# A change to a kernel

A Trainium2 kernel in raw Bass. Each change is traced through the code before it is run; then its result is given, and at the end why.

## The inputs

From the reference program:

~~~python
kernel_name = 'mk_adaln_d1_jaxref_r4_a8c630'
_drawn_inputs = setup_inputs
def setup_inputs(seed: int=0):
    np.random.seed(seed)
    _w = jnp.asarray
    def _L0_attn_setup():
        import jax, jax.numpy as jnp
        import numpy as np
        B, S, DIM = (2, 512, 256)
        H, DH = (16, 64)
        WIN = 128
        key = jax.random.key(seed)
        k1, k2, k3 = jax.random.split(key, 3)
        x = jax.random.normal(k1, (B, S, DIM), dtype=jnp.float32)
        Wqkv = jax.random.normal(k2, (DIM, 3 * H * DH), dtype=jnp.float32) * DIM ** (-0.5)
        Wout = jax.random.normal(k3, (H * DH, DIM), dtype=jnp.float32) * (H * DH) ** (-0.5)
        return {'x': x, 'Wqkv': Wqkv, 'Wout': Wout}
    _L0_attn_in = _L0_attn_setup()
    def _L0_ffn_setup():
        import math
        import jax, jax.numpy as jnp
        import numpy as np
        B, L, D, FF, E, K = (4, 512, 256, 1024, 8, 2)
        CAPACITY_FACTOR = 1.25
        T = B * L
        CAP = math.ceil(CAPACITY_FACTOR * T * K / E)
        key = jax.random.key(seed)
        ks = jax.random.split(key, 7)
        return {'h': jax.random.normal(ks[0], (B, L, D), dtype=jnp.float32), 'gate_w': 0.02 * jax.random.normal(ks[1], (E, D), dtype=jnp.float32), 'gate_b': jnp.zeros((E,), dtype=jnp.float32), 'W1': 0.02 * jax.random.normal(ks[2], (E, D, FF), dtype=jnp.float32), 'b1': jnp.zeros((E, FF), dtype=jnp.float32), 'W2': 0.02 * jax.random.normal(ks[3], (E, FF, D), dtype=jnp.float32), 'b2': jnp.zeros((E, D), dtype=jnp.float32)}
    _L0_ffn_in = _L0_ffn_setup()
    _L0_c = _w((lambda *s: np.random.randn(*s).astype(np.float32) * 0.05)(2, 256))
    _L0_wmod = _w((lambda *s: np.random.randn(*s).astype(np.float32) * 0.05)(256, 6 * 256) * 256 ** (-0.5))
    _d = {'L0_attn_x': _L0_attn_in['x'], 'L0_attn_Wqkv': _L0_attn_in['Wqkv'], 'L0_attn_Wout': _L0_attn_in['Wout'], 'L0_ffn_gate_w': _L0_ffn_in['gate_w'], 'L0_ffn_gate_b': _L0_ffn_in['gate_b'], 'L0_ffn_W1': _L0_ffn_in['W1'], 'L0_ffn_b1': _L0_ffn_in['b1'], 'L0_ffn_W2': _L0_ffn_in['W2'], 'L0_ffn_b2': _L0_ffn_in['b2'], 'L0_c': _L0_c, 'L0_wmod': _L0_wmod}
    _x0 = _d['L0_attn_x']
    _d['L0_attn_x'] = jax.random.normal(jax.random.fold_in(jax.random.key(seed), 1), (2, 2048, 256), dtype=_x0.dtype)
    del _x0
    return _d
def setup_inputs(seed=0):
    import zlib
    import numpy as np
    out = dict(_drawn_inputs(seed))
    spreads = {'L0_ffn_gate_b': (0.0, 0.8), 'L0_ffn_b1': (0.0, 0.8), 'L0_ffn_b2': (0.0, 0.8)}
    factors = {'L0_ffn_gate_w': 5.811, 'L0_ffn_W1': 7.522, 'L0_ffn_W2': 6.024}
    for name, (base, spread) in spreads.items():
        noise = np.random.default_rng([zlib.crc32(name.encode()), seed]).standard_normal(out[name].shape)
        drawn = base * np.exp(spread * noise) if base else spread * noise
        out[name] = jnp.asarray(drawn.astype(out[name].dtype))
    for name, factor in factors.items():
        out[name] = (out[name] * factor).astype(out[name].dtype)
    return out
~~~

## The kernel

This version passes the check below. Parts that the changes do not touch are left out, as marked.

~~~python
from contextlib import ExitStack
import concourse.bass as bass
from concourse import mybir
ALU = mybir.AluOpType
ACT = mybir.ActivationFunctionType
AX = mybir.AxisListType
F32 = mybir.dt.float32
F16 = mybir.dt.float16
BF16 = mybir.dt.bfloat16
I32 = mybir.dt.int32
U32 = mybir.dt.uint32
U16 = mybir.dt.uint16
W_SCALE = 64.0
SPLIT_PRODUCTS = ((0, 0), (0, 1), (1, 0))
MASKED = -3.0e38
P = 128
D = 256
KD = D // P
H, DH = 16, 64
PAIRS = H // 2
HALF = P // 2
QUADRANTS = ((0, 0), (1, 1), (0, 1), (1, 0))
INNER = H * DH
CHUNK = 512
TILES = CHUNK // P
FF, E, K = 1024, 8, 2
FT = FF // P
# ... lines 28 to 33 left out
def build(nc, x_in, wqkv_in, wout_in, gate_w, gate_b, w1_in, b1_in, w2_in, b2_in, c_in, wmod_in, out):
    B, S, _ = x_in.shape
    T = B * S
    NT = T // P
    NC = T // CHUNK
    CPB = S // CHUNK
    CAP = 640
    SLOTS = E * K * CAP
    ST = K * CAP // P
    NPART = ((0, 512), (512, 512), (1024, 256))
    FAR = 100000.0
    x_rows = x_in.rearrange("b s d -> (b s) d")
    out_rows = out.rearrange("b s d -> (b s) d")
    w1v = w1_in.rearrange("e (k p) n -> e p k n", p=P)
    w2v = w2_in.rearrange("e (f p) n -> e p f n", p=P)
# ... lines 49 to 54 stand in the diff
        def alloc(stack):
            return lambda name, shape, dt: stack.enter_context(nc.sbuf_tensor(name, shape, dt))
        def sem(name):
            return whole.enter_context(nc.semaphore(name))
        keep_sb = alloc(whole)
        modrow = keep_sb("modrow", [P, B, 4, D], F32)
        b1T = keep_sb("b1T", [P, E, FT], F32)
# ... lines 62 to 75 stand in the diff
                eng.wait_ge(consts, 2)
            for s, v in ready:
                eng.wait_ge(s, v)
        def load_expert(sp, dst, e):
            sp.dma_start(dst[:, 0, :].rearrange("p (k n) -> p k n", k=KD),
                         w1v[bass.ds(e, 1)].rearrange("e p k n -> (e p) k n")).then_inc(w_loaded, 16)
            sp.dma_start(dst[:, 1, :].rearrange("p (f n) -> p f n", f=FT),
# ... lines 83 to 87 left out
        with attn_stack:
            sb = alloc(attn_stack)
            ps = lambda name, shape, dt: attn_stack.enter_context(nc.psum_tensor(name, shape, dt))
            wqkv = big[:].rearrange("p (a b c) -> p a b c", a=KD, b=2)
            x = sb("x", [P, NT, D], F32)
            wout = sb("wout", [P, PAIRS, 2, D], F16)
            hT = sb("hT", [P, 2, KD, 2, CHUNK], F16)
# ... lines 95 to 98 left out
            prob = sb("prob", [P, 2, TILES, P], F32)
            probT = sb("probT", [P, 2, TILES, P], F32)
            probT_split = sb("probT_split", [P, 2, TILES, 2, P], F32)
            xn = sb("xn", [P, TILES, D], F32)
            h32 = sb("h32", [P, KD, CHUNK], F32)
            h2 = sb("h2", [P, TILES, D], F32)
            packed = sb("packed", [P, TILES, ROW], F16)
            token_no = sb("token_no", [P, NT], F32)
            h2T = sb("h2T", [P, 2, KD, CHUNK], F16)
            gated = sb("gated", [P, 2, D], F32)
            empty_row = sb("empty_row", [P, ROW], F16)
            identf = sb("identf", [P, P], F32)
            onesf = sb("onesf", [P, P], F32)
            ones16 = sb("ones16", [P, P], F16)
            above16 = sb("above16", [P, P], F16)
            above = sb("above", [P, P], F32)
            first_row = sb("first_row", [P, P], BF16)
# ... lines 116 to 122 stand in the diff
            gbB = sb("gbB", [P, E], F32)
            expert_no = sb("expert_no", [P, E], F32)
            choice_base = sb("choice_base", [P, TILES, K], F32)
            half_neg = sb("half_neg", [P, TILES], F32)
# ... lines 127 to 129 left out
            stats = [sb(f"stats{i}", [P, TILES, 6], F32) for i in range(2)]
            meanvar = [sb(f"meanvar{i}", [P, TILES, 2], F32) for i in range(2)]
# ... lines 132 to 140 left out
            carry = sb("carry", [P, K, E], F32)
            pos = sb("pos", [P, TILES, K], F32)
            posc = sb("posc", [P, TILES, K], F32)
            slot = sb("slot", [P, TILES, K], F32)
            drop = sb("drop", [P, TILES, K], F32)
            send = sb("send", [P, TILES, K], U32)
            score = [ps(f"score{i}", [P, TILES, 2 * P], F32) for i in range(2)]
            pt = ps("pt", [P, TILES, P], F32)
            pv = ps("pv", [P, CHUNK], F32)
            gen = [ps(f"gen{i}", [P, 512], F32) for i in range(2)]
# ... lines 151 to 162 stand in the diff
                for s in range(TILES):
                    op = dve.bn_stats(st[:, s, :], x[:, tile0 + s, :])
                op.then_inc(stat_sem, 1)
                stand_ge(dve, (stat_sem, n))
                for s in range(TILES):
                    op = dve.bn_aggr(mv[:, s, :], st[:, s, :])
                op.then_inc(mv_sem, 1)
            def norm_rows(dve, tile0, dst, mv, rs, rs_sem, xn_sem, n):
                dve.wait_ge(rs_sem, n)
                for s in range(TILES):
                    op = dve.tensor_scalar(dst[:, s, :], x[:, tile0 + s, :], mv[:, s, 0:1], rs[:, 1, s:s + 1],
                                           ALU.subtract, ALU.mult)
                op.then_inc(xn_sem, 1)
            def reciprocal_std(pool, mv, rs, mv_sem, var_sem, rs_sem, n):
                stand_ge(pool, (mv_sem, n))
# ... lines 178 to 299 stand in the diff
            LAG = 4
# ... lines 301 to 307 stand in the diff
                v_tiles = {12: 0, 13: 1, 14: 2, 16: 3}
                return [("qk"[i % 2], (i - LAG) // 2)] + ([("v", 0, v_tiles[i])] if i in v_tiles else [])
            def chunk_groups(first, last):
                names = []
                for i in STEPS:
                    if not first:
# ... lines 314 to 335 left out
            gen_full = [sem(f"gen_full{i}") for i in range(2)]
            gen_free = [sem(f"gen_free{i}") for i in range(2)]
            (scores_done, merged, maxed, exp_done, rinv_ready, norm_ready, pt_done,
             probT_ready, cur_ready, prev_ready, pv_done, attn_hi, attn_lo, k_halo, v_halo) = (sem(n) for n in (
                 "scores_done", "merged", "maxed", "exp_done", "rinv_ready", "norm_ready", "pt_done", "probT_ready", "cur_ready", "prev_ready", "pv_done", "attn_hi", "attn_lo",
                 "k_halo", "v_halo"))
            x2_ready, r_stat, r_mv, r_var, r_rstd, r_xn, r_scaled, r_h2, r_pack_hi, r_pack = (
                sem(n) for n in ("x2_ready", "r_stat", "r_mv", "r_var", "r_rstd", "r_xn", "r_scaled",
                                 "r_h2", "r_pack_hi", "r_pack"))
            r_soft, r_exp, r_count, r_send, sent = (sem(n) for n in ("r_soft", "r_exp", "r_count", "r_send", "sent"))
            def batch(c):
                return c // CPB
            def rows_seen(eng, c):
                if isinstance(c, int) and c == NC:
                    eng.wait_ge(sent, 16 * TILES * K * (NC - 1))
                else:
                    eng.wait_ge(prev_ready, H * c + 2)
            def route_scale(eng, c):
                eng.wait_ge(r_xn, c)
                eng.tensor_tensor(h2[:], h2[:], modrow[:, batch(c - 1), 2:3, :].to_broadcast([P, TILES, D]), ALU.mult).then_inc(r_scaled, 1)
            def route_shift(eng, c):
                eng.wait_ge(r_scaled, c)
                eng.tensor_tensor(h2[:], h2[:], modrow[:, batch(c - 1), 1:2, :].to_broadcast([P, TILES, D]), ALU.add).then_inc(r_h2, 1)
# ... lines 359 to 367 stand in the diff
                    xt = out_rows.rearrange("(c t p) d -> c p t d", p=P, t=TILES)
                    for c in range(NC):
                        if c == NC - 1:
                            load_expert(sp, w32, 0)
                        sp.wait_ge(x2_ready, 2 * (c + 1))
                        sp.dma_start(xt[c], x[:, c * TILES:(c + 1) * TILES, :]).then_inc(x2_sent, 16)
                    sp.wait_ge(x2_sent, 16 * NC)
                @block.tensor
                def _(pe):
# ... lines 377 to 380 left out
                    def ln_transposes(c, cn, label):
                        pe.wait_ge(ln_xn, cn + 1)
                        for kd in range(KD):
                            dst, full = claim(c, (label, kd))
                            for s in range(TILES):
                                mm = pe.transpose(dst[:, s * P:(s + 1) * P], xn[:, s, kd * P:(kd + 1) * P], identf[:])
                            mm.then_inc(full, 1)
                    def project_qk(c, name):
                        cn = c + 1
                        j = name[1]
# ... lines 391 to 396 stand in the diff
                            for kd in range(KD):
                                mm = pe.matmul(dst[:], wqkv[:, kd, a, col:col + P], hT[:, cn % 2, kd, b, :],
                                               start=(n == 0), stop=(n == 5))
                                n += 1
# ... lines 401 to 406 stand in the diff
                            for a, b in SPLIT_PRODUCTS:
                                for kd in range(KD):
                                    mm = pe.matmul(dst[:], hT[:, cn % 2, kd, a, s * P:(s + 1) * P],
                                                   wqkv[:, kd, b, 2 * INNER + half * 512:2 * INNER + (half + 1) * 512],
                                                   start=(n == 0), stop=(n == 5))
                                    n += 1
                            mm.then_inc(full, 1)
# ... lines 414 to 438 left out
                    def transposes(c, h):
# ... lines 440 to 444 left out
                        mm.then_inc(pt_done, 1)
                    def weighted_values(c, u):
                        n_unit, j, part = H * c + u, u // 2, u % 2
                        pe.wait_ge(prev_ready, n_unit + 1)
                        pe.wait_ge(cur_ready, n_unit + 1)
                        if part == 0:
                            at_least(pe, attn_lo, PAIRS * c + j)
                        if u % (H // 2) == 0:
                            half = u // (H // 2)
                            for s in range(TILES):
                                bank, before = group(c - 1, ("v", half, s))
                                pe.wait_ge(gen_free[bank], before + 1)
                        for hd in range(2):
                            r, h = DH * hd, 2 * j + hd
                            mm = pe.matmul(pv[r:r + DH, 2 * part * P:(2 * part + 2) * P], v[:, 2 * part + 1, h * DH:(h + 1) * DH],
                                           probT_split[:, part, 2 * hd:2 * hd + 2].rearrange("p a m q -> p (a m q)")[:, P:3 * P],
                                           start=True, stop=False, skip_group_check=True)
                        for i in range(2):
                            b = 2 * part + i
                            for hd in range(2):
                                r, h = DH * hd, 2 * j + hd
                                mm = pe.matmul(pv[r:r + DH, b * P:(b + 1) * P], v[:, b + i, h * DH:(h + 1) * DH],
                                               probT_split[:, part, 2 * hd + i, i, :], start=False, stop=True,
# ... lines 468 to 473 stand in the diff
                            for s in range(2):
                                t = 2 * p + s
                                n = 0
                                for j in range(PAIRS):
                                    for a, b in SPLIT_PRODUCTS:
                                        mm = pe.matmul(dst[:, s * D:(s + 1) * D], attn[:, j, a, t * P:(t + 1) * P],
                                                       wout[:, j, b, :], start=(n == 0), stop=(n == 3 * PAIRS - 1))
                                        n += 1
                            mm.then_inc(full, 1)
                    def route_transposes(c):
                        pe.wait_ge(r_pack, c)
                        for part in range(2):
# ... lines 486 to 491 left out
                            mm.then_inc(full, 1)
                    def route_logits(c):
# ... lines 494 to 504 left out
                        mm.then_inc(full, 1)
                    def route_counts(c):
                        pe.wait_ge(r_soft, 11 * c)
                        dst, full = claim(c, ("counts",))
                        KE = K * E
                        hot = onehot[:].rearrange("p s c e -> p s (c e)")
                        for s in range(TILES + 1):
                            last = min(s, TILES - 1)
                            for m in range(last + 1):
                                mm = pe.matmul(dst[:, s * KE:(s + 1) * KE], above16[:] if m == s else ones16[:], hot[:, m, :],
                                               start=(m == 0), stop=(m == last))
                        mm.then_inc(full, 1)
                    def chunk(c, first, last):
# ... lines 518 to 526 stand in the diff
                                route_logits(c)
                            if not first and i == 15:
# ... lines 529 to 531 left out
                            for name in [] if last else projections_at(i):
                                if name[0] == "v":
                                    project_v(c, 0, [name[2]])
                                else:
                                    project_qk(c, name)
# ... lines 537 to 547 stand in the diff
                            transposes(0, i - 2)
                        project_v(-1, i // 2, range(2 * (i % 2), 2 * (i % 2) + 2))
# ... lines 550 to 556 left out
                @block.scalar
                def _(act):
                    def ln_modulate(c, cn, label):
# ... lines 560 to 565 stand in the diff
                                           bias=modcol[:, kd, bass.ds(b, 1)], scale=modcol[:, 2 + kd, bass.ds(b, 1)])\
                               .then_inc(gen_free[bank], 1)
                    def projected(c, name):
                        cn = c + 1
                        bank, before = group(c, name)
# ... lines 571 to 576 stand in the diff
                            dst = k[:, name[1], P:]
                        act.activation(dst, gen[bank][:], ACT.Copy, scale=(DH ** -0.5 if name[0] == "q" else 1.0) / W_SCALE).then_inc(gen_free[bank], 1)
                    def values(c, name):
                        cn = c + 1
                        bank, before = group(c, name)
                        act.wait_ge(gen_full[bank], before + 1)
                        act.wait_ge(v_halo, 2 * cn + name[1] + 1)
                        act.activation(v[:, 1 + name[2], name[1] * 512:(name[1] + 1) * 512], gen[bank][:], ACT.Copy,
                                       scale=1 / W_SCALE).then_inc(gen_free[bank], 1)
                    def exponentials(c, h):
# ... lines 587 to 592 left out
                        mm.then_inc(exp_done, 1)
                    def copy_probT(c, h):
# ... lines 595 to 597 left out
                        act.activation(probT[:, h % 2], pt[:], ACT.Copy).then_inc(probT_ready, 1)
                    def attn_high(c, j):
# ... lines 600 to 602 left out
                        act.activation(attn[:, j, 0, :], pv[:], ACT.Copy).then_inc(attn_hi, 1)
# ... lines 604 to 613 left out
                    def route_exp(c):
                        act.wait_ge(r_soft, 11 * (c - 1) + 3)
                        act.activation(logit[:], logit[:], ACT.Exp).then_inc(r_exp, 1)
                    def chunk(c, first, last):
# ... lines 618 to 637 left out
                        if not last:
                            for s in range(TILES):
# ... lines 640 to 646 stand in the diff
                    for i in range(LAG):
                        if i >= 1:
# ... lines 649 to 661 left out
                def _(dve):
                    def clip(cn):
                        return cn % NC
                    def ln_first(cn):
                        norm_stats(dve, clip(cn) * TILES, stats[0], meanvar[0], ln_stat, ln_mv, cn + 1)
                    def ln_second(cn):
                        norm_rows(dve, clip(cn) * TILES, xn, meanvar[0], rstd[0], ln_rstd, ln_xn, cn + 1)
                    def ln_high(c, cn, label):
# ... lines 670 to 672 left out
                        dve.tensor_copy(hT[:, cn % 2, :, 0, :], h32[:]).then_inc(ln_hi, 1)
# ... lines 674 to 751 left out
                    def route_slots(c):
                        n = 8 * (c - 1)
                        KE = K * E
# ... lines 755 to 771 left out
                        dve.scalar_tensor_tensor(slot[:], topf[:], float(K * CAP), posc[:], ALU.mult, ALU.add).then_inc(r_count, 4)
                        dve.wait_ge(r_count, n + 8)
                        dve.tensor_tensor(send[:], slot[:], drop[:], ALU.add).then_inc(r_send, 1)
                    def chunk(c, first, last):
                        for i in STEPS:
# ... lines 777 to 792 left out
                            if not first and i == 8:
                                route_tokens(c)
                            if not first and i == 12:
                                route_top(c)
                            if i == 10 and not last:
                                ln_high(c, c + 2, "lnT")
                        attn_low(c, PAIRS - 1)
# ... lines 800 to 819 stand in the diff
                        if i == 1:
                            ln_second(2)
# ... lines 822 to 836 left out
                def _(pool):
                    def ln_rstd_of(cn):
                        reciprocal_std(pool, meanvar[0], rstd[0], ln_mv, ln_var, ln_rstd, cn + 1)
                    def ln_low(cn):
                        pool.wait_ge(ln_hi, cn + 1)
                        pool.tensor_tensor(hT[:, cn % 2, :, 1, :], h32[:], hT[:, cn % 2, :, 0, :], ALU.subtract).then_inc(ln_lo, 1)
# ... lines 843 to 861 left out
                    def chunk(c, first, last):
                        for i in STEPS:
# ... lines 864 to 875 left out
                            if not first and 16 <= i < 16 + TILES:
                                scatter(c, [i - 16])
                        if first:
                            pool.wait_ge(zero_sent, 16 * (SLOTS // P))
                        if not last:
                            ln_rstd_of(c + 3)
                        if not first and not last:
# ... lines 883 to 889 stand in the diff
                    split_keys(0, 0)
# ... lines 891 to 894 left out
                    reciprocal_std(pool, meanvar[1], rstd[1], r_mv, r_var, r_rstd, NC)
                    scatter(NC, range(TILES))
                    pool.wait_ge(sent, 16 * TILES * K * NC)
        ffn_stack = ExitStack()
        with ffn_stack:
            sb = alloc(ffn_stack)
            ps = lambda name, shape, dt: ffn_stack.enter_context(nc.psum_tensor(name, shape, dt))
# ... lines 902 to 939 left out
                def _(sp):
                    def load_weights(e):
                        if not isinstance(e, int) or e > 0:
                            sp.wait_ge(w_lo, 4 * e)
                        load_expert(sp, w32, e)
                    def load_rows(e, par):
                        if e > 1:
                            all_sent(sp, DG * (e - 1))
                        sp.dma_start(rows[:, par].bitcast(U16), rowv[bass.ds(e, 1)].rearrange("e p t d -> (e p) t d")).then_inc(rows_loaded[par], 16)
                    load_rows(0, 0)
                    sp.dma_start(b2B[:], b2_in.partition_broadcast(P)).then_inc(b2_loaded, 16)
                    def expert(e, par, last):
                        if not last:
                            load_weights(e + 1)
                            load_rows(e + 1, 1 - par)
                    for e in range(E):
                        expert(e, e % 2, e == E - 1)
# ... lines 957 to 1180 left out
~~~

## The check

Each version is built for the chip and then run in the instruction-level simulator with its race detector on. The run must end, and the outputs must be finite and agree with the reference within bounds. A version can fail by a data race, a semaphore race, a deadlock, NaN or inf, wrong values, a read of memory that it has not written, or a refusal by the build. The simulator fills memory that was never written with NaN and refuses most reads of bytes that still belong to an earlier tile. The race detector takes semaphore waits and drains, with what follows from them, as order. Queue order serves between TensorE's matmuls and transposes, except in the row-tile case below; on another engine it does not order a compute instruction's write after an earlier compute instruction's read, whatever the distance. It also counts as data races, when nothing orders them, two engines on one PSUM bank and 32-partition quadrant, reads included; two matmuls from different row tiles of one tiling mode into one bank and quadrant; and two Pool instructions in which different Q7 cores both read or both write the same 16 partitions, the cores being counted from each operand's start partition. A wait on an engine's compute instruction covers its earlier compute instructions. Most reads of SBUF or PSUM bytes last written under another tensor's name are refused, padding included.

## Change 1, to the kernel above

~~~diff
--- before.py
+++ after.py
@@ -49,6 +49,7 @@
     TOKEN = slice(2 * D, 2 * D + 2)
     GATES = slice(2 * D + 2, 2 * D + 2 + 2 * K)
     ROW = 2 * D + 2 + 2 * K
+    mod_dram = nc.dram_tensor("mod_rows", (B, 4, D), F32, kind="Internal").ap()
     xbuf = nc.dram_tensor("slot_inputs", (SLOTS, ROW), U16, kind="Internal").ap()
     whole = ExitStack()
     with whole:
@@ -62,14 +63,16 @@
         big = keep_sb("big", [P, KD * 2 * 3 * INNER], F16)
         w32 = big[:, 0:4 * KD * FF].bitcast(F32).rearrange("p (m n) -> p m n", m=2)
         ident16 = keep_sb("ident16", [P, P], F16)
-        x0_loaded, x_loaded, small_loaded, zero_sent, x2_sent = (
-            sem(n) for n in ("x0_loaded", "x_loaded", "small_loaded", "zero_sent", "x2_sent"))
+        x0_loaded, x1_loaded, x_loaded, zero_sent, x2_sent = (
+            sem(n) for n in ("x0_loaded", "x1_loaded", "x_loaded", "zero_sent", "x2_sent"))
+        c_loaded, mod_col_loaded, mod_row_loaded, gate_loaded, mod_stored, mod_spread = (
+            sem(n) for n in ("c_loaded", "mod_col_loaded", "mod_row_loaded", "gate_loaded", "mod_stored", "mod_spread"))
         stage_loaded = [sem(f"stage_loaded{i}") for i in range(4)]
-        consts, b1_loaded, stage_scaled, rows_made, token_put = (
-            sem(n) for n in ("consts", "b1_loaded", "stage_scaled", "rows_made", "token_put"))
+        consts, b1_loaded, rows_made, token_put = (
+            sem(n) for n in ("consts", "b1_loaded", "rows_made", "token_put"))
         w_loaded = sem("w_loaded")
-        exp_c, sil, sil_b, mod_mm, mod_row, split_hi, split_lo = (
-            sem(n) for n in ("exp_c", "sil", "sil_b", "mod_mm", "mod_row", "split_hi", "split_lo"))
+        exp_c, sil, mod_mm, mod_col, mod_row, split_hi, split_lo = (
+            sem(n) for n in ("exp_c", "sil", "mod_mm", "mod_col", "mod_row", "split_hi", "split_lo"))
         def stand_ge(eng, *waits):
             ready = [(s, v if isinstance(v, int) else eng.compute_val(v)) for s, v in waits]
             if not all(isinstance(v, int) for _, v in ready):
@@ -116,7 +119,6 @@
             no_prev = sb("no_prev", [P, P], BF16)
             cT = sb("cT", [P, KD, B], F32)
             silT = sb("silT", [P, 3, KD * B], F32)
-            silB = sb("silB", [P, KD * B, P], F32)
             modcol = sb("modcol", [P, 4, B], F32)
             gwT = sb("gwT", [P, KD, E], F32)
             gate16 = sb("gate16", [P, KD, 2, E], F16)
@@ -151,12 +153,20 @@
             stage = [t[:, i * 2048:(i + 1) * 2048]
                      for t in (q[:].rearrange("p a b -> p (a b)"), attn[:].rearrange("p a b c -> p (a b c)").bitcast(F32))
                      for i in range(2)]
-            wmod = k[:].rearrange("p a b -> p (a b)")[:, 0:KD * 6 * D].rearrange("p (k n) -> p k n", k=KD)
+            wmod = v[:, 1:4, :].rearrange("p a b -> p (a b)").rearrange("p (k n) -> p k n", k=KD)
+            mod_flat = score[1][0:B].rearrange("p a b -> p (a b)")
+            mod_rows = h2[0:B]
             stage_src = [wqkv_in.rearrange("(k p) n -> p k n", p=P)[:, :, i * INNER:(i + 1) * INNER] for i in range(3)]
             stage_src.append(wout_in.rearrange("(j p) n -> p j n", p=P))
             stage_view = [stage[i].rearrange("p (k n) -> p k n", k=KD if i < 3 else PAIRS) for i in range(4)]
-            def stage_dst(i, part):
-                return wqkv[:, :, part, i * INNER:(i + 1) * INNER] if i < 3 else wout[:, :, part, :]
+            def stage_half(i, h):
+                if i < 3:
+                    return stage_view[i][:, :, h * 512:(h + 1) * 512]
+                return stage_view[i][:, h * 4:(h + 1) * 4, :]
+            def stage_dst(i, h, part):
+                if i < 3:
+                    return wqkv[:, :, part, i * INNER + h * 512:i * INNER + (h + 1) * 512]
+                return wout[:, h * 4:(h + 1) * 4, part, :]
             ln_stat, ln_mv, ln_var, ln_rstd, ln_xn, ln_hi, ln_lo = (
                 sem(n) for n in ("ln_stat", "ln_mv", "ln_var", "ln_rstd", "ln_xn", "ln_hi", "ln_lo"))
             def norm_stats(dve, tile0, st, mv, stat_sem, mv_sem, n):
@@ -178,122 +188,6 @@
                 pool.tensor_scalar(rs[:, 0, :], mv[:, :, 1], 1e-5, None, ALU.add).then_inc(var_sem, 1)
                 pool.wait_ge(var_sem, n)
                 pool.tensor_tensor(rs[:, 1, :], rs[:, 0, :], half_neg[:], ALU.pow).then_inc(rs_sem, 1)
-            with nc.Block() as block:
-                @block.sync
-                def _(sp):
-                    for b in range(B):
-                        sp.dma_start(cT[:, :, b], c_in[b].rearrange("(k p) -> p k", p=P), allow_slow_non_contiguous=True)\
-                          .then_inc(small_loaded, 16)
-                    sp.dma_start(wmod, wmod_in.rearrange("(k p) n -> p k n", p=P)).then_inc(small_loaded, 16)
-                    for kd in range(KD):
-                        sp.dma_start(gwT[:, kd, :], gate_w[:, kd * P:(kd + 1) * P].rearrange("e p -> p e"),
-                                     allow_slow_non_contiguous=True).then_inc(small_loaded, 16)
-                    sp.dma_start(gbB[:], gate_b.partition_broadcast(P)).then_inc(small_loaded, 16)
-                    xt = x_rows.rearrange("(t p) d -> p t d", p=P)
-                    sp.dma_start(x[:, 0:TILES, :], xt[:, 0:TILES, :]).then_inc(x0_loaded, 16)
-                    for i in range(4):
-                        sp.dma_start(stage_view[i], stage_src[i]).then_inc(stage_loaded[i], 16)
-                    sp.dma_start(x[:, TILES:, :], xt[:, TILES:, :]).then_inc(x_loaded, 16)
-                    sp.dma_start(b1T[:].rearrange("p e f -> p (e f)"), b1_in.rearrange("e (f p) -> p (e f)", p=P),
-                                 allow_slow_non_contiguous=True).then_inc(b1_loaded, 16)
-                @block.gpsimd
-                def _(pool):
-                    pool.memset(onesf[:], 1.0)
-                    pool.memset(identf[:], 0.0).then_inc(consts, 1)
-                    pool.wait_ge(consts, 1)
-                    pool.affine_select(out=identf[:], in_=identf[:], pattern=[[-1, P]], compare_op=ALU.not_equal,
-                                       fill=1.0, base=0, channel_multiplier=1)
-                    pool.affine_select(out=above[:], in_=onesf[:], pattern=[[1, P]], compare_op=ALU.is_gt,
-                                       fill=0.0, base=0, channel_multiplier=-1)
-                    pool.iota(token_no[:], pattern=[[P, NT]], base=0, channel_multiplier=1, allow_small_or_imprecise_dtypes=True)
-                    pool.iota(expert_no[:], pattern=[[1, E]], base=0, channel_multiplier=0,
-                              allow_small_or_imprecise_dtypes=True).then_inc(consts, 1)
-                    reciprocal_std(pool, meanvar[0], rstd[0], ln_mv, ln_var, ln_rstd, 1)
-                    for i in range(2, 4):
-                        pool.wait_ge(split_hi, i + 1)
-                        pool.tensor_tensor(stage_dst(i, 1), stage_view[i], stage_dst(i, 0), ALU.subtract).then_inc(split_lo, 1)
-                @block.vector
-                def _(dve):
-                    dve.memset(first_row[:], 0.0)
-                    dve.memset(empty_row[:], 0.0).then_inc(rows_made, 1)
-                    dve.wait_ge(rows_made, 1)
-                    dve.memset(empty_row[:, TOKEN].bitcast(I32), int(FAR))
-                    for r in (0, DH):
-                        dve.memset(first_row[r:r + 1, :], 1.0)
-                    dve.memset(no_prev[:], MASKED)
-                    dve.memset(carry[:], 0.0)
-                    for c in range(K):
-                        dve.memset(choice_base[:, :, c:c + 1], float(c * CAP))
-                    dve.memset(half_neg[:], -0.5)
-                    dve.wait_ge(consts, 2)
-                    dve.tensor_copy(ident16[:], identf[:])
-                    dve.tensor_copy(ones16[:], onesf[:])
-                    dve.tensor_copy(above16[:], above[:])
-                    dve.wait_ge(exp_c, 1)
-                    dve.tensor_scalar(silT[:, 1, :], silT[:, 0, :], 1.0, None, ALU.add).then_inc(sil, 1)
-                    dve.wait_ge(sil, 1)
-                    dve.reciprocal(silT[:, 2, :], silT[:, 1, :]).then_inc(sil, 1)
-                    dve.wait_ge(sil, 2)
-                    dve.tensor_tensor(silT[:, 0, :], silT[:, 2, :], cT[:].rearrange("p k b -> p (k b)"), ALU.mult).then_inc(sil, 1)
-                    dve.wait_ge(sil, 3)
-                    dve.tensor_copy(silB[:], silT[:, 0, :].unsqueeze(2).to_broadcast([P, KD * B, P])).then_inc(sil_b, 1)
-                    dve.tensor_scalar(gate16[:, :, 0, :], gwT[:], W_SCALE, None, ALU.mult).then_inc(sil, 1)
-                    dve.wait_ge(sil, 4)
-                    dve.scalar_tensor_tensor(gate16[:, :, 1, :], gwT[:], W_SCALE, gate16[:, :, 0, :], ALU.mult, ALU.subtract)
-                    dve.wait_ge(x0_loaded, 16)
-                    norm_stats(dve, 0, stats[0], meanvar[0], ln_stat, ln_mv, 1)
-                    norm_rows(dve, 0, xn, meanvar[0], rstd[0], ln_rstd, ln_xn, 1)
-                    dve.wait_ge(mod_mm, 1)
-                    mc = gen[0][:, 0:4 * B].rearrange("p (j b) -> p j b", b=B)
-                    dve.tensor_copy(modcol[:, 0:2, :], mc[:, 0:2, :])
-                    dve.tensor_scalar(modcol[:, 2:4, :], mc[:, 2:4, :], 1.0, None, ALU.add)
-                    for i in range(2):
-                        dve.wait_ge(split_hi, i + 1)
-                        dve.scalar_tensor_tensor(stage_dst(i, 1), stage_view[i], W_SCALE, stage_dst(i, 0),
-                                                 ALU.mult, ALU.subtract).then_inc(split_lo, 1)
-                    for b in range(B):
-                        dve.wait_ge(mod_mm, 2 + b)
-                        ga, gb = score[b][:, 0:1, :], score[b][:, 3:4, :]
-                        dve.tensor_copy(modrow[:, b, 1:2, :], score[b][:, 1:2, :])
-                        dve.tensor_scalar(modrow[:, b, 2:3, :], score[b][:, 2:3, :], 1.0, None, ALU.add)
-                        for n, (gate, row) in enumerate(((ga, 0), (gb, 3))):
-                            dve.tensor_scalar(gated[:, 0:1, :], gate, 0.0, 2.0, ALU.is_ge, ALU.mult).then_inc(mod_row, 1)
-                            dve.tensor_scalar(h2[:, 0:1, :], gate, -1.0, None, ALU.mult).then_inc(mod_row, 1)
-                            dve.wait_ge(mod_row, 8 * b + 4 * n + 2)
-                            dve.scalar_tensor_tensor(gated[:, 1:2, :], gate, 0.25, h2[:, 0:1, :], ALU.max, ALU.max).then_inc(mod_row, 1)
-                            dve.wait_ge(mod_row, 8 * b + 4 * n + 3)
-                            dve.scalar_tensor_tensor(modrow[:, b, row:row + 1, :], gated[:, 0:1, :], -1.0,
-                                                     gated[:, 1:2, :], ALU.add, ALU.mult).then_inc(mod_row, 1)
-                            dve.wait_ge(mod_row, 8 * b + 4 * n + 4)
-                @block.scalar
-                def _(act):
-                    act.wait_ge(small_loaded, 16 * (B + KD + 2))
-                    act.activation(silT[:, 0, :], cT[:].rearrange("p k b -> p (k b)"), ACT.Exp, scale=-1.0).then_inc(exp_c, 1)
-                    for i in range(4):
-                        act.wait_ge(stage_loaded[i], 16)
-                        if i >= 2:
-                            act.activation(stage_view[i], stage_view[i], ACT.Copy, scale=W_SCALE).then_inc(stage_scaled, 1)
-                            act.wait_ge(stage_scaled, i - 1)
-                        act.activation(stage_dst(i, 0), stage_view[i], ACT.Copy, scale=1.0 if i >= 2 else W_SCALE).then_inc(split_hi, 1)
-                @block.tensor
-                def _(pe):
-                    pe.wait_ge(sil, 3)
-                    pe.wait_ge(small_loaded, 16 * (B + KD + 2))
-                    silm = silT[:, 0, :].rearrange("p (k b) -> p k b", b=B)
-                    for j in range(4):
-                        for kd in range(KD):
-                            mm = pe.matmul(gen[0][:, j * B:(j + 1) * B], wmod[:, kd, j * P:(j + 1) * P], silm[:, kd, :],
-                                           start=(kd == 0), stop=(kd == KD - 1))
-                    mm.then_inc(mod_mm, 1)
-                    pe.wait_ge(sil_b, 1)
-                    for b in range(B):
-                        flat = score[b][:].rearrange("p a b -> p (a b)")
-                        for half in range(2):
-                            for kd in range(KD):
-                                mm = pe.matmul(flat[:, half * 512:(half + 1) * 512], silB[:, kd * B + b, :],
-                                               wmod[:, kd, 2 * D + half * 512:2 * D + (half + 1) * 512],
-                                               start=(kd == 0), stop=(kd == KD - 1))
-                        mm.then_inc(mod_mm, 1)
             ln_groups = [("lnT", 0), ("lnT", 1)]
             route_groups = [("h2T", 0), ("h2T", 1), ("logits",), ("counts",)]
             out_groups = [("out", 0), ("out", 1)]
@@ -301,7 +195,7 @@
             STEPS = range(LAG, H + LAG)
             v_half = lambda half: [("v", half, s) for s in range(TILES)]
             qk_pair = lambda j: [("q", j), ("k", j)]
-            HEAD_QK = sum([qk_pair(j) for j in range(PAIRS)], [])
+            HEAD_QK = [("q", j) for j in range(PAIRS)] + [("k", j) for j in range(PAIRS)]
             HEAD_V = v_half(0) + v_half(1)
             HEAD = [("ln0", 0), ("ln0", 1)] + HEAD_QK + ln_groups + HEAD_V
             def projections_at(i):
@@ -359,9 +253,128 @@
             def route_low(eng, c):
                 eng.wait_ge(r_pack_hi, c)
                 eng.tensor_tensor(packed[:, :, D:2 * D], h2[:], packed[:, :, 0:D], ALU.subtract).then_inc(r_pack, 1)
+            def load_inputs(sp):
+                xt = x_rows.rearrange("(t p) d -> p t d", p=P)
+                wm = wmod_in.rearrange("(k p) n -> p k n", p=P)
+                sp.dma_start(x[:, 0:TILES, :], xt[:, 0:TILES, :]).then_inc(x0_loaded, 16)
+                for b in range(B):
+                    sp.dma_start(cT[:, :, b], c_in[b].rearrange("(k p) -> p k", p=P), allow_slow_non_contiguous=True)\
+                      .then_inc(c_loaded, 16)
+                sp.dma_start(wmod[:, :, 0:2 * D], wm[:, :, 0:2 * D]).then_inc(mod_col_loaded, 16)
+                for i in range(2):
+                    sp.dma_start(stage_view[i], stage_src[i]).then_inc(stage_loaded[i], 16)
+                sp.dma_start(wmod[:, :, 2 * D:], wm[:, :, 2 * D:]).then_inc(mod_row_loaded, 16)
+                sp.dma_start(stage_view[2], stage_src[2]).then_inc(stage_loaded[2], 16)
+                sp.dma_start(x[:, TILES:2 * TILES, :], xt[:, TILES:2 * TILES, :]).then_inc(x1_loaded, 16)
+                sp.dma_start(stage_view[3], stage_src[3]).then_inc(stage_loaded[3], 16)
+                sp.dma_start(x[:, 2 * TILES:, :], xt[:, 2 * TILES:, :]).then_inc(x_loaded, 16)
+                for kd in range(KD):
+                    sp.dma_start(gwT[:, kd, :], gate_w[:, kd * P:(kd + 1) * P].rearrange("e p -> p e"),
+                                 allow_slow_non_contiguous=True).then_inc(gate_loaded, 16)
+                sp.dma_start(gbB[:], gate_b.partition_broadcast(P)).then_inc(gate_loaded, 16)
+                sp.wait_ge(mod_row, 6)
+                sp.dma_start(mod_dram, mod_rows).then_inc(mod_stored, 16)
+                sp.dma_start(b1T[:].rearrange("p e f -> p (e f)"), b1_in.rearrange("e (f p) -> p (e f)", p=P),
+                             allow_slow_non_contiguous=True).then_inc(b1_loaded, 16)
+                sp.wait_ge(mod_stored, 16)
+                sp.dma_start(modrow[:], mod_dram.partition_broadcast(P)).then_inc(mod_spread, 16)
+            def make_constants(pool):
+                pool.memset(onesf[:], 1.0)
+                pool.memset(identf[:], 0.0).then_inc(consts, 1)
+                pool.wait_ge(consts, 1)
+                pool.affine_select(out=identf[:], in_=identf[:], pattern=[[-1, P]], compare_op=ALU.not_equal,
+                                   fill=1.0, base=0, channel_multiplier=1)
+                pool.affine_select(out=above[:], in_=onesf[:], pattern=[[1, P]], compare_op=ALU.is_gt,
+                                   fill=0.0, base=0, channel_multiplier=-1)
+                pool.iota(token_no[:], pattern=[[P, NT]], base=0, channel_multiplier=1, allow_small_or_imprecise_dtypes=True)
+                pool.iota(expert_no[:], pattern=[[1, E]], base=0, channel_multiplier=0,
+                          allow_small_or_imprecise_dtypes=True).then_inc(consts, 1)
+                pool.memset(k[:, :, 0:P], 0.0).then_inc(k_halo, PAIRS)
+                pool.memset(v[:, 0, :], 0.0).then_inc(v_halo, 2)
+                reciprocal_std(pool, meanvar[0], rstd[0], ln_mv, ln_var, ln_rstd, 1)
+            def small_constants(dve):
+                dve.memset(first_row[:], 0.0)
+                dve.memset(empty_row[:], 0.0).then_inc(rows_made, 1)
+                dve.wait_ge(rows_made, 1)
+                dve.memset(empty_row[:, TOKEN].bitcast(I32), int(FAR)).then_inc(rows_made, 1)
+                for r in (0, DH):
+                    dve.memset(first_row[r:r + 1, :], 1.0)
+                dve.memset(no_prev[:], MASKED)
+                dve.memset(carry[:], 0.0)
+                for c in range(K):
+                    dve.memset(choice_base[:, :, c:c + 1], float(c * CAP))
+                dve.memset(half_neg[:], -0.5)
+                for n in range(2):
+                    dve.memset(score[n][HALF:, :, 0:HALF], 0.0)
+                dve.wait_ge(consts, 2)
+                dve.tensor_copy(ident16[:], identf[:])
+                dve.tensor_copy(ones16[:], onesf[:])
+                dve.tensor_copy(above16[:], above[:])
+            def silu(dve):
+                dve.wait_ge(exp_c, 1)
+                dve.tensor_scalar(silT[:, 1, :], silT[:, 0, :], 1.0, None, ALU.add).then_inc(sil, 1)
+                dve.wait_ge(sil, 1)
+                dve.reciprocal(silT[:, 2, :], silT[:, 1, :]).then_inc(sil, 1)
+                dve.wait_ge(sil, 2)
+                dve.tensor_tensor(silT[:, 0, :], silT[:, 2, :], cT[:].rearrange("p k b -> p (k b)"), ALU.mult).then_inc(sil, 1)
+            def mod_columns(dve):
+                dve.wait_ge(mod_mm, 1)
+                mc = pt[:, 0, 0:4 * B].rearrange("p (j b) -> p j b", b=B)
+                dve.tensor_copy(modcol[:, 0:2, :], mc[:, 0:2, :])
+                dve.tensor_scalar(modcol[:, 2:4, :], mc[:, 2:4, :], 1.0, None, ALU.add).then_inc(mod_col, 1)
+            def weight_low(dve, i, h):
+                dve.wait_ge(split_hi, 2 * i + h + 1)
+                dve.scalar_tensor_tensor(stage_dst(i, h, 1), stage_half(i, h), W_SCALE, stage_dst(i, h, 0),
+                                         ALU.mult, ALU.subtract).then_inc(split_lo, 1)
+            def weight_both(dve, i, h):
+                dve.wait_ge(stage_loaded[i], 16)
+                dve.tensor_scalar(stage_dst(i, h, 0), stage_half(i, h), W_SCALE, None, ALU.mult).then_inc(split_hi, 1)
+                weight_low(dve, i, h)
+            def gate_weights(dve):
+                dve.wait_ge(gate_loaded, 16 * (KD + 1))
+                dve.tensor_scalar(gate16[:, :, 0, :], gwT[:], W_SCALE, None, ALU.mult).then_inc(sil, 1)
+                dve.wait_ge(sil, 4)
+                dve.scalar_tensor_tensor(gate16[:, :, 1, :], gwT[:], W_SCALE, gate16[:, :, 0, :], ALU.mult, ALU.subtract)
+            def mod_gates(dve):
+                raw = mod_flat.rearrange("p (r d) -> p r d", r=4)
+                gates, made = raw[:, 0:4:3, :], mod_rows[:, 0:4:3, :]
+                step = gated[0:B]
+                minus = prob[0:B, 1].rearrange("p (r a) q -> p r (a q)", r=2)
+                dve.wait_ge(mod_mm, 2)
+                dve.tensor_copy(mod_rows[:, 1, :], raw[:, 1, :]).then_inc(mod_row, 1)
+                dve.tensor_scalar(mod_rows[:, 2, :], raw[:, 2, :], 1.0, None, ALU.add).then_inc(mod_row, 1)
+                dve.tensor_scalar(step, gates, 0.0, 2.0, ALU.is_ge, ALU.mult).then_inc(mod_row, 1)
+                dve.tensor_scalar(minus, gates, -1.0, None, ALU.mult).then_inc(mod_row, 1)
+                dve.wait_ge(mod_row, 4)
+                dve.scalar_tensor_tensor(minus, gates, 0.25, minus, ALU.max, ALU.max).then_inc(mod_row, 1)
+                dve.wait_ge(mod_row, 5)
+                dve.scalar_tensor_tensor(made, step, -1.0, minus, ALU.add, ALU.mult).then_inc(mod_row, 1)
+            def weight_high(act, i, h):
+                act.wait_ge(stage_loaded[i], 16)
+                act.activation(stage_dst(i, h, 0), stage_half(i, h), ACT.Copy, scale=W_SCALE).then_inc(split_hi, 1)
+            def mod_col_products(pe):
+                pe.wait_ge(sil, 3)
+                pe.wait_ge(mod_col_loaded, 16)
+                silm = silT[:, 0, :].rearrange("p (k b) -> p k b", b=B)
+                for j in range(4):
+                    for kd in range(KD):
+                        mm = pe.matmul(pt[:, 0, j * B:(j + 1) * B], wmod[:, kd, j * P:(j + 1) * P], silm[:, kd, :],
+                                       start=(kd == 0), stop=(kd == KD - 1))
+                mm.then_inc(mod_mm, 1)
+            def mod_row_products(pe):
+                pe.wait_ge(mod_row_loaded, 16)
+                silm = silT[:, 0, :].rearrange("p (k b) -> p k b", b=B)
+                for half in range(2):
+                    for kd in range(KD):
+                        mm = pe.matmul(mod_flat[:, half * 512:(half + 1) * 512], silm[:, kd, :],
+                                       wmod[:, kd, 2 * D + half * 512:2 * D + (half + 1) * 512],
+                                       start=(kd == 0), stop=(kd == KD - 1))
+                mm.then_inc(mod_mm, 1)
             with nc.Block() as block:
                 @block.sync
                 def _(sp):
+                    load_inputs(sp)
+                    sp.wait_ge(rows_made, 2)
                     with sp.Fori(0, SLOTS // P) as i:
                         sp.dma_start(xbuf[bass.ts(i, P), :], empty_row[:].bitcast(U16)).then_inc(zero_sent, 16)
                     sp.wait_ge(zero_sent, 16 * (SLOTS // P))
@@ -391,6 +404,8 @@
                         col = j * P + (INNER if name[0] == "k" else 0)
                         if name == ("q", 0):
                             pe.wait_ge(ln_lo, cn + 1)
+                        if cn == 0 and j % 4 == 0:
+                            pe.wait_ge(split_lo, 1 + j // 4 + (2 if name[0] == "k" else 0))
                         dst, full = claim(c, name)
                         n = 0
                         for a, b in SPLIT_PRODUCTS:
@@ -401,6 +416,8 @@
                         mm.then_inc(full, 1)
                     def project_v(c, half, tiles=range(TILES)):
                         cn = c + 1
+                        if cn == 0:
+                            pe.wait_ge(split_lo, 5 + half)
                         for s in tiles:
                             dst, full = claim(c, ("v", half, s))
                             n = 0
@@ -468,6 +485,8 @@
                                                skip_group_check=True)
                         mm.then_inc(pv_done, 1)
                     def project_out(c):
+                        if c == 0:
+                            pe.wait_ge(split_lo, 8)
                         pe.wait_ge(attn_lo, PAIRS * (c + 1))
                         for p in range(2):
                             dst, full = claim(c, ("out", p))
@@ -518,9 +537,9 @@
                         for i in STEPS:
                             if i < H or not last:
                                 scores(c, i)
+                            weighted_values(c, i - 4)
                             if i - 2 < H or not last:
                                 transposes(c, i - 2)
-                            weighted_values(c, i - 4)
                             if not first and i == 10:
                                 route_transposes(c)
                             if not first and i == 11:
@@ -537,11 +556,14 @@
                         if not last:
                             project_v(c, 1)
                         project_out(c)
+                    mod_col_products(pe)
                     ln_transposes(-1, 0, "ln0")
-                    for j in range(PAIRS):
-                        project_qk(-1, ("q", j))
-                        project_qk(-1, ("k", j))
+                    for name in HEAD_QK:
+                        if name == ("k", 4):
+                            mod_row_products(pe)
+                        project_qk(-1, name)
                     ln_transposes(-1, 1, "lnT")
+                    pe.wait_ge(mod_row, 6)
                     for i in range(LAG):
                         scores(0, i)
                         if i >= 2:
@@ -560,6 +582,8 @@
                         for kd in range(KD):
                             bank, before = group(c, (label, kd))
                             stand_ge(act, (gen_full[bank], before + 1))
+                            if cn == 0:
+                                act.wait_ge(mod_col, 1)
                             at_least(act, ln_lo, cn)
                             b = batch(clip(cn))
                             act.activation(h32[:, kd, :], gen[bank][:], ACT.Identity,
@@ -571,6 +595,8 @@
                         act.wait_ge(gen_full[bank], before + 1)
                         if name[0] == "q":
                             at_least(act, scores_done, H * c + 2 * name[1] + 2)
+                            if cn == 0 and name[1] % 4 == 0:
+                                act.wait_ge(split_lo, 2 + name[1] // 2)
                             dst = q[:, name[1], :]
                         else:
                             act.wait_ge(k_halo, PAIRS * cn + name[1] + 1)
@@ -640,7 +666,13 @@
                                 values(c, ("v", 1, s))
                     def clip(cn):
                         return cn % NC
+                    act.wait_ge(c_loaded, 16 * B)
+                    act.activation(silT[:, 0, :], cT[:].rearrange("p k b -> p (k b)"), ACT.Exp, scale=-1.0).then_inc(exp_c, 1)
+                    for h in range(2):
+                        weight_high(act, 0, h)
                     ln_modulate(-1, 0, "ln0")
+                    for h in range(2):
+                        weight_high(act, 1, h)
                     for name in HEAD_QK:
                         projected(-1, name)
                     ln_modulate(-1, 1, "lnT")
@@ -800,20 +832,36 @@
                         if not last:
                             keep_v(c, 1)
                             ln_first(c + 3)
+                        if first:
+                            dve.wait_ge(mod_spread, 16)
                         add_attention(c, 0)
                         if not last:
                             ln_second(c + 3)
                         add_attention(c, 1)
-                    dve.memset(k[:, :, 0:P], 0.0).then_inc(k_halo, PAIRS)
-                    dve.memset(v[:, 0, :], 0.0).then_inc(v_halo, 2)
+                    small_constants(dve)
+                    silu(dve)
+                    dve.wait_ge(x0_loaded, 16)
+                    ln_first(0)
+                    ln_second(0)
+                    mod_columns(dve)
+                    weight_low(dve, 0, 0)
                     ln_high(-1, 0, "ln0")
-                    for n, name in enumerate(HEAD_QK):
-                        if n == 3:
-                            dve.wait_ge(x_loaded, 16)
-                            ln_first(1)
-                        if n == 5:
-                            ln_second(1)
+                    dve.wait_ge(ln_hi, 1)
+                    dve.tensor_tensor(hT[:, 0, :, 1, :], h32[:], hT[:, 0, :, 0, :], ALU.subtract).then_inc(ln_lo, 1)
+                    weight_low(dve, 0, 1)
+                    for h in range(2):
+                        weight_low(dve, 1, h)
+                    dve.wait_ge(x1_loaded, 16)
+                    ln_first(1)
+                    for h in range(2):
+                        weight_both(dve, 2, h)
+                    ln_second(1)
+                    mod_gates(dve)
                     ln_high(-1, 1, "lnT")
+                    for h in range(2):
+                        weight_both(dve, 3, h)
+                    gate_weights(dve)
+                    dve.wait_ge(x_loaded, 16)
                     ln_first(2)
                     for i in range(LAG):
                         softmax_step(0, i, False)
@@ -883,7 +931,7 @@
                             pool.wait_ge(sent, 16 * TILES * K * c)
                     limit = pool.to_reg(SLOTS - 1)
                     zero = pool.to_reg(0.0)
-                    ln_low(0)
+                    make_constants(pool)
                     ln_rstd_of(1)
                     ln_low(1)
                     ln_rstd_of(2)
~~~

### Trace

1. Hunks in order.
- `mod_dram` is a DRAM scratch of (B, 4, D).
- Semaphores are split per load: `x1_loaded`, `c_loaded`, `mod_col_loaded`, `mod_row_loaded`, `gate_loaded`; `mod_stored`, `mod_spread` and `mod_col` are new as well.
- `silB` goes. `wmod` moves from `k` to `v[:, 1:4, :]`, `mod_flat` is `score[1][0:B]`, `mod_rows` is `h2[0:B]`, and stages are handled in halves.
- The setup block is deleted, with its closing barrier.
- `HEAD_QK` becomes all q, then all k.
- Helper functions hold the old setup work. SP runs `load_inputs` and waits `rows_made` 2.
- PE gains `split_lo` waits, puts `weighted_values` before `transposes`, and inserts the mod products.
- ACT gains waits on `mod_col` and `split_lo`, and `weight_high`.
- DVE gets the new prologue and the `mod_spread` wait. Pool gets `make_constants`.

2. Shapes. `v[:, 1:4, :]` is 3*1024 = 3072 elements, and `wmod` needs 2*1536 = 3072. `mod_flat` is [2, 1024], two banks, and each matmul fills 512 columns of one bank. `minus` is `prob[0:B, 1]`, [2, 4, 128] regrouped as [2, 2, 256], which matches `gates` = rows 0 and 3. Each DVE instruction in `mod_gates` has at most one PSUM tensor, and its SBUF inputs start at partition 0. All legal.

3. Weight halves. `split_hi` runs 1, 2 (stage 0, ACT), 3, 4 (stage 1, ACT), then 5 to 8 (DVE). DVE has waited for 4 before its own increments, so no wait can be met by the wrong one. `split_lo` comes from DVE alone, 1 to 8. PE waits 1 at q0, 2 at q4, 3 at k0, 4 at k4, 5 and 6 for the v halves, and 8 for `wout`. q4 reads columns 512 onward, which is stage 0 half 1, so 2 is exact. Each low part waits on its high part, so both are covered.

4. Is `q` overwritten while it still stages weights? `stage[0]` is `q[:, 0:4]` and `stage[1]` is `q[:, 4:8]`. ACT waits `2 + name[1] // 2`: 2 at q0 (both halves of stage 0 read), 4 at q4 (stage 1 read). ACT's own reads precede, and DVE's waits on `split_hi` cover them. Closed. `attn` stages 2 and 3, and its first overwrite, `attn_high(0, 0)`, follows `pv_done`. That needs softmax results from DVE work placed after `weight_both(dve, 3, h)`. Closed.

5. Is `wmod` in `v` overwritten early? `mod_row_products` runs before k4. ACT writes `v[:, 1 + s]` after the `gen_full` of a later PE group, and a wait on PE covers its earlier matmuls. Pool's memset touches only `v[:, 0, :]`. Disjoint.

6. Constants without the barrier. Pool increments `consts` to 2, DVE waits for it, and PE's first use of `identf` waits `ln_xn` 1, which is later on DVE. `half_neg` is a DVE memset before `ln_mv`, on which Pool waits. Pool's `token_no` is covered too, since DVE had waited `consts` 2. `empty_row` is read after `rows_made` 2. `gate16` and `gbB` are complete or waited on by DVE before the first chunk.

7. Halos. Pool adds `PAIRS` to `k_halo` and 2 to `v_halo`. ACT waits 1 to 8 and 1 to 2 for cn = 0 before freeing the k and v groups, so readers behind those groups see the zeros. Later halo increments stand in omitted lines; the v ones come from `keep_v`, which belongs to the chunk phase after the head.

8. SiLU and column modulation. `c_loaded` reaches 32, then `exp_c`, then `sil` 1, 2, 3. PE waits `sil` 3 and the column load and writes `pt` columns 0 to 7; DVE reads them after `mod_mm` 1. ACT waits `mod_col` 1 before reading `modcol`. PE next writes `pt` in `transposes`, behind `mod_row` 6. No overlap of two engines on the bank.

9. Row modulation. `mod_mm` reaches 2, DVE reads `score[1]`, and `mod_row` climbs 1, 2, 3, 4, 5, 6. The in-place max waits 4 and the final product waits 5. The formula is (2*(g>=0) - 1) * max(g, 0.25, -g), as before. PE waits `mod_row` 6 before `scores(0, 0)`. SP waits 6, stores, waits `mod_stored` 16, and only then reads `mod_dram` back; the Trainium skill's DMA page says that a DMA that reads what an earlier DMA wrote has to wait for the first one's full completion count. DVE waits `mod_spread` 16 before `add_attention(0, 0)`, and the rewrite of `h2` comes after that. The rewrite of `prob` slot 1 follows scores issued behind `mod_row` 6. Closed.

10. Score banks. Formerly the row products filled both score tensors on 128 partitions. Now `score[n][HALF:, :, 0:HALF]` is set to zero, and `score[1]` gets only two rows besides. Is another part read unwritten? With a window of 128, queries 64 and up never see keys 0 to 63 of the previous block, which is exactly the memset corner. The matmuls of `scores` are left out, so whether the opposite corner is always written cannot be shown. The memset precedes `mod_row` 6, hence every score matmul. It lies in quadrants 2 and 3, while the mod rows lie in quadrant 0. The PSUM page of the Trainium skill says a start matmul clears bits only in the quadrants written, so nothing crosses over.

11. LN of chunk 0. DVE now writes the low half of `hT` after `ln_hi` 1 and raises `ln_lo` to 1. Pool's `ln_low(1)` waits `ln_hi` 2, later on DVE, so `ln_lo` 2 is ordered. `ln_first(1)` rewrites `meanvar[0]`; its earlier reader `norm_rows` fed PE, then ACT, then `ln_high`, and `wait_ge(ln_hi, 1)` closes that chain. `xn` is rewritten by `ln_second(1)` behind the same chain.

12. Head cycle? DVE at `mod_gates` needs PE at k4. PE needs ACT to free q and k groups, and ACT needs `split_lo` 4 and `k_halo` 8; both come before `mod_gates` or from Pool. `ln_second(1)` needs Pool's `ln_rstd_of(1)`, which needs `ln_mv` 2 from the `ln_first(1)` already issued. PE at lnT needs `ln_xn` 2, issued before `mod_gates`. `x1_loaded` and `x_loaded` have no wait before them on SP. No cycle.

13. The swap in the chunk. At i = 4 PE does `weighted_values(0, 0)` and then `transposes(0, 2)`. The former needs `prev_ready` and `cur_ready` 1, from unit 0, transposed in the `LAG` loop at i = 2. At i = 10 unit 6 needs its transpose from step 8; at i = 19 unit 15 needs step 17. `probT` has two slots, so the copy of unit i-2 must itself follow the split of unit i-4; the split cannot depend on that copy. The even steps also wait `attn_lo` for pair (i-4)/2 - 1, whose last product was at step i-1. Where DVE places that `attn_low` against the split of unit i-2 is in omitted lines, so a cycle there is neither shown nor excluded. For overwrites, a later `pt_done` now implies more PE work than before, while `pv_done` implies one transpose less; its use as such a proof is not printed.

14. Weighing. Every printed buffer move, count and wait closes. The riskiest new access is the staging in `q`, closed by `act.wait_ge(split_lo, 2 + name[1] // 2)`. The remaining risk sits in hidden lines: a cycle at the swapped PE calls first, an unwritten score corner second. The forecast is a pass.

Verdict before the run: it passes the check (chance of passing: 73 in 100).

### Result

The version passed the check. It also gave the right result on a Trainium2 chip.

## Why change 1 passed

A near version read memory that it had not written, or went out of bounds:

~~~text
RuntimeError: Attempt to read data for psum tensor score0 (id: 1) accessed memory that's partially uninitialized
~~~

From that version to this one:

~~~diff
--- before.py
+++ after.py
@@ -305,4 +305,6 @@
                     dve.memset(choice_base[:, :, c:c + 1], float(c * CAP))
                 dve.memset(half_neg[:], -0.5)
+                for n in range(2):
+                    dve.memset(score[n][HALF:, :, 0:HALF], 0.0)
                 dve.wait_ge(consts, 2)
                 dve.tensor_copy(ident16[:], identf[:])
~~~

The place most likely to break is the score PSUM. The deleted block ran `pe.matmul(flat[:, half * 512:(half + 1) * 512], silB[:, kd * B + b, :],` for both `b`. That filled all 128 partitions and all 1024 columns of `score[0]` and `score[1]`. The new `mod_flat = score[1][0:B]` writes two partitions of `score[1]` and nothing of `score[0]`.

With a window of 128, queries 64 and up see no key 0 to 63 of the previous block, so that quarter needs no product. The score matmuls and their reader stand in left-out lines; likely the products skip this corner while the reader takes the whole row.

The line that keeps it right is `dve.memset(score[n][HALF:, :, 0:HALF], 0.0)`. It runs in `small_constants(dve)`, ahead of `mod_gates(dve)`, and PE does `pe.wait_ge(mod_row, 6)` before `scores(0, i)`, so it is ordered before every score product.

The near version differs only by this loop, and its run stopped with `psum tensor score0` `partially uninitialized`. The old row products had initialized those bytes as a side effect. That unwritten memory may as a rule not be read is the check's rule, and the message applies it. On the chip this version gave the right result; the near version on a chip is not run.

The trace in hindsight. The forecast was right. Step 10 decided it: it saw that the old row products had filled both score tensors, that the new ones do not, and that the memset covers the corner outside the window before any score product. Step 14 named the staging in `q` as the riskiest access and put an unwritten score corner, the opposite one that step 10 left open, only second among hidden risks; the near run shows that the corner under the memset is the place that breaks when the memset is missing. Steps 10 and 13 rested on left-out lines. The pass settles both for the simulator: no byte read from the opposite corner is unwritten, and the swapped PE calls form no cycle; the chip run also ended correctly. Step 7 left the later halo increments to omitted lines, and the race detector found nothing there.

To carry over. When a change deletes or shrinks a setup write that borrowed a PSUM tensor, check whether later whole-tensor reads relied on it for parts that the real products never write, and find the explicit write, ordered before them, that replaces it.
